# A change to a kernel

A Trainium2 kernel in raw Bass. Each change is traced through the code before it is run; then its result is given, and at the end why.

## The inputs

From the reference program:

~~~python
kernel_name = 'mk_gnn_resnorm_d4_gnn_r32_0ad430'
~~~

The reference program's inputs, by name, type and shape:

~~~text
x: float32 [3125, 128]
src: int32 [53125]
dst: int32 [53125]
edge_attr_20: float32 [53125, 20]
edge_attr_64: float32 [53125, 64]
edge_weight: float32 [53125]
L0_gnn_eps: float32 [4]
L0_gnn_W1: float32 [4, 32, 128]
L0_gnn_b1: float32 [4, 32]
L0_gnn_g1: float32 [4, 32]
L0_gnn_bt1: float32 [4, 32]
L0_gnn_W2: float32 [4, 32, 32]
L0_gnn_b2: float32 [4, 32]
L0_gnn_g2: float32 [4, 32]
L0_gnn_bt2: float32 [4, 32]
L0_gnn_W3: float32 [4, 128, 32]
L0_gnn_b3: float32 [4, 128]
L1_gnn_W1: float32 [128, 320]
L1_gnn_b1: float32 [128]
L1_gnn_W2: float32 [128, 128]
L1_gnn_b2: float32 [128]
L1_gnn_U1: float32 [128, 256]
L1_gnn_c1: float32 [128]
L1_gnn_U2: float32 [128, 128]
L1_gnn_c2: float32 [128]
L2_gnn_W1: float32 [3, 128, 256]
L2_gnn_W2: float32 [3, 256, 128]
L2_gnn_gamma: float32 [3, 256]
L2_gnn_beta: float32 [3, 256]
L2_gnn_t: float32 [3]
L3_gnn_W_in: float32 [128, 128]
L3_gnn_b_in: float32 [128]
L3_gnn_W_f: float32 [128, 20]
L3_gnn_b_f: float32 [128]
L3_gnn_W_out: float32 [128, 128]
L3_gnn_b_out: float32 [128]
~~~

## The kernel

This version passes the check below. Parts that the changes do not touch are left out, as marked.

~~~python
import numpy as np
import concourse.bass as bass
import concourse.mybir as mybir
from contextlib import ExitStack
F32, BF16, F16 = mybir.dt.float32, mybir.dt.bfloat16, mybir.dt.float16
I32, I16 = mybir.dt.int32, mybir.dt.int16
ALU = mybir.AluOpType
ACT = mybir.ActivationFunctionType
AX = mybir.AxisListType
N = 3125
E = 53125
D = 128
P = 125
NT = N // P
NC = E // P
CR = 85
CJ = NC // CR
UH = 3
US = 2 * UH
STEPS = (NC + US - 1) // US
WN = 20
NW = (N + WN - 1) // WN
F = 4
WG = 4
NG = (NW + WG - 1) // WG
WCOLS = NT * WN
WBASE = 512
NKEY = NW + NT
SC = 4
KEPT = 9500
PW = 450
PIECES = [(j, j * PW, min(PW, N - j * PW)) for j in range((N + PW - 1) // PW)]
# ... lines 33 to 35 left out
GL, GH = 4, 32
FE, FR = 64, 20
ROW = 24
ONE_C, RCUT_C, DST_C, SRC_C = 20, 21, 22, 23
AL, AH = 3, 256
EPS_MSG = 1e-7
EPS_BN = 1e-5
EPS_LN = 1e-5
# ... lines 44 to 49 stand in the diff
class Steps:
    def __init__(self, eng, sem, base=0, apart=False):
        self.eng, self.sem, self.base, self.n, self.apart = eng, sem, base, 0, apart
    def __call__(self, ins):
        self.n += 1
        ins.then_inc(self.sem, 1)
        self.eng.wait_ge(self.sem, self.base + self.n)
        if self.apart:
            self.eng.nop(nofuse=True)
class Words:
    def __init__(self, region, at=0, end=None):
        self.region, self.at, self.end = region, at, end or region.shape[1]
    def __call__(self, rows, cols, dt=F32):
        words = cols if dt in (F32, I32) else (cols + 1) // 2
        ap = self.region[:, self.at:self.at + words]
        self.at += words
        assert self.at <= self.end, (self.at, self.end)
        return (ap if dt == F32 else ap.bitcast(dt))[0:rows, 0:cols]
def build(nc, a, out):
    ctx = ExitStack()
    with ctx, nc.allow_non_contiguous_dma(reason="small columns"):
        used, held = {}, []
        def sem(name):
            used[name] = used.get(name, 0) + 1
            held.append(nc.alloc_semaphore(f"{name}_{used[name]}"))
            return held[-1]
# ... lines 76 to 80 left out
        adj_all = ctx.enter_context(nc.sbuf_tensor("adj", [P, NT * N + WN - 5], F16))
        adj = adj_all[:, 0:NT * N].rearrange("p (s n) -> p s n", n=N)
        work = ctx.enter_context(nc.sbuf_tensor("work", [128, 4 * N], F32))
        small = ctx.enter_context(nc.sbuf_tensor("small", [128, 1256], F32))
        ranges = ctx.enter_context(nc.sbuf_tensor("ranges", [1, RW], I32))
        ident = ctx.enter_context(nc.sbuf_tensor("ident", [128, 128], F32))
        pay = ctx.enter_context(nc.sbuf_tensor("pay", [P, 2 * SC * ROW], F32))
        ps = ctx.enter_context(nc.psum_tensor("ps", [128, 8, 512], F32))
        T = [work[:, k * N:(k + 1) * N] for k in range(4)]
        p_rows = nc.dram_tensor("p_rows", (N, D), F32, kind="Internal").ap()
        h_rows = nc.dram_tensor("h_rows", (N, D), F32, kind="Internal").ap()
        edge_rows = nc.dram_tensor("edge_rows", (E, ROW), F32, kind="Internal").ap()
        deg_row = nc.dram_tensor("deg_row", (1, N), F32, kind="Internal").ap()
        places = nc.dram_tensor("places", (P, NC), I32, kind="Internal").ap()
        over_d = nc.dram_tensor("over_d", (NC,), I32, kind="Internal").ap()
        x_kept = nc.dram_tensor("x_kept", (D, N), F32, kind="Internal").ap()
        G = dict(nc=nc, a=a, out=out, sem=sem, adj=adj, adj_all=adj_all, over_d=over_d, adj_words=adj_all[:, :].bitcast(F32), work=work, small=small,
                 ranges=ranges, ident=ident, ps=ps, T=T, p_rows=p_rows, h_rows=h_rows, edge_rows=edge_rows,
                 deg_row=deg_row, x_kept=x_kept, pay=pay, places=places)
# ... lines 100 to 113 left out
def load_range(nc, eng, ranges, row, w, steps, size):
    word = eng.value_load(ranges[0:1, bass.ds(w + NT * row, 1)], min_val=0, max_val=(NC << 8) + steps)
    return nc.s_assert_within(word >> 8, 0, NC), nc.s_assert_within(word & 255, 1, steps)
class Passed:
    def __init__(self, nc, eng, steps):
        self.nc, self.eng, self.top = nc, eng, NT * steps
        self.register = eng.alloc_register(f"steps_{nc.get_next_instruction_name()}")
        eng.reg_mov(self.register, 0)
    def now(self):
        return self.nc.s_assert_within(self.eng.snap(self.register, min_val=1, max_val=self.top), 1, self.top)
    def add(self, steps):
        self.eng.reg_add(self.register, self.register, steps)
def first_of_all(q):
    return isinstance(q, int) and q == 0
MAGIC = 12582912.0
def prepare(G, keep):
    nc, a, sem, work, ranges, ident, ps = (G[k] for k in ("nc", "a", "sem", "work", "ranges", "ident", "ps"))
# ... lines 131 to 133 left out
    ROWS = CJ * P
    o_ = Words(work, 0, KEPT)
    dst_i, src_i = o_(CR, ROWS, I32), o_(CR, ROWS, I32)
# ... lines 137 to 140 left out
    place, earlier, chosen, hot = ([o_(P, n, dt) for _ in range(2)] for n, dt in (
# ... lines 142 to 152 left out
    table, tmp, first, steps_n = w_(1, RW), w_(1, NT), w_(1, NT), w_(1, NT)
    NB = NT + NT % 2
    bin_id, bins = w_(P, NB), w_(1, NB + 1)
    before, rest = w_(P, P, BF16), w_(P, P, BF16)
    ident16 = ident[:, :].bitcast(BF16).rearrange("p (c t) -> p c t", t=2)[0:CR, 0:CR, 1]
    s_rows, s_load, s_const, s_v = sem("rows_loaded"), sem("sources_loaded"), sem("constants_ready"), sem("vector_step")
    s_keys, s_keym, s_hot, s_rank = sem("keys_ready"), sem("keys_reduced"), sem("bin_hot"), sem("bin_ranked")
    s_chosen, s_placed, s_bin, s_scan = sem("chosen"), sem("placed"), sem("bin_end_kept"), sem("bin_scanned")
    s_p, s_early = sem("pool_step"), sem("earlier_edges_read_out")
    s_parts, s_pick, s_moved = sem("row_parts_ready"), sem("picks_ready"), sem("chunks_moved")
    s_out, s_over, s_listed = sem("lows_read_out"), sem("list_ready"), sem("list_written")
    MOVES = [(4 + h, h) for h in range(2)]
    HALF = F * NW // 2
    with nc.Block() as block:
        @block.sync
        def _(eng):
            eng.dma_start(dst_i, a["dst"].rearrange("(r c) -> r c", r=CR)).then_inc(s_rows, 16)
            eng.dma_start(src_i, a["src"].rearrange("(r c) -> r c", r=CR)).then_inc(s_rows, 16)
            eng.dma_start(raw_s, a["src_cols"][:, :]).then_inc(s_load, 16)
            eng.wait_ge(s_over, 1)
            eng.dma_start(over_d.rearrange("(r j) -> r j", r=CR), over_i).then_inc(s_listed, 16)
            eng.wait_ge(s_listed, 16)
# ... lines 175 to 335 left out
            def hots(k, h):
                eng.tensor_scalar(hot[k], hi, bin_id[:, bass.ds(h, 1)], None, ALU.is_equal).then_inc(s_hot, 1)
# ... lines 338 to 370 left out
    nc, sem, work, ps, adj_all, adj, places, over_d = (
        G[k] for k in ("nc", "sem", "work", "ps", "adj_all", "adj", "places", "over_d"))
    key_v, low_v, key_c, low_c, over_n, over, place_i = (keep[k] for k in (
        "key_v", "low_v", "key_c", "low_c", "over_n", "over", "place_i"))
# ... lines 375 to 380 left out
    s_const, s_code, s_used, s_kept = sem("constants_ready"), sem("hots_ready"), sem("hots_used"), sem("window_kept")
    s_over, s_x, s_sum, s_added = sem("list_loaded"), sem("listed_hot"), sem("listed_summed"), sem("listed_added")
    s_place = sem("places_saved")
# ... lines 384 to 394 left out
        def _(eng):
            eng.dma_start(over, over_d.rearrange("(o c) -> o c", o=1)).then_inc(s_over, 16)
            eng.dma_start(places[:, :], place_i).then_inc(s_place, 16)
            eng.wait_ge(s_place, 16)
        @block.gpsimd
        def _(eng):
            imprecise = dict(allow_small_or_imprecise_dtypes=True)
            eng.iota(code, pattern=[[1, WCOLS]], base=0, channel_multiplier=0, **imprecise).then_inc(s_const, 1)
            eng.iota(base_w, pattern=[[WBASE, NW]], base=0, channel_multiplier=0, **imprecise).then_inc(s_const, 1)
            eng.memset(adj_all[:, NT * N:NT * N + WN - 5], 0.0).then_inc(s_const, 1)
            eng.iota(low_iota, pattern=[[1, P]], base=0, channel_multiplier=0, **imprecise).then_inc(s_const, 1)
# ... lines 406 to 467 left out
def gin(G):
    nc, a, sem, small, ident, ps, adj, T = (G[k] for k in ("nc", "a", "sem", "small", "ident", "ps", "adj", "T"))
    s_ = Words(small)
# ... lines 471 to 473 left out
    w1l, w1e, w2l, w3l = s_(D, GH), s_(D, GH), s_(GH, GH), s_(GH, D)
# ... lines 475 to 481 left out
    rest = y_(P, NT * GH).rearrange("p (s c) -> p s c", c=GH)
    X, S, zb, h = T[1], T[2], T[3][0:GH, :], T[2][0:GH, :]
    halves = [(0, 0, 16), (1, 16, NT)]
    s_load, s_merge, s_v = sem("weights_loaded"), sem("merge_ready"), sem("vector_step")
    s_wl, s_xa, s_xv = sem("layer_weights_ready"), sem("x_by_scalar"), sem("x_by_vector")
    s_y, s_hi, s_parts = sem("y_ready"), sem("y_high_ready"), sem("y_parts_ready")
# ... lines 488 to 492 left out
    with nc.Block() as block:
        @block.sync
        def _(eng):
            for dst, src in ((T[0], a["x"]), (w1, a["gin_w1"]), (w2, a["gin_w2"]), (w3, a["gin_w3"]),
                             (b3, a["gin_b3"]),
                             (eps, a["gin_eps"].rearrange("(o l) -> o l", o=1).to_broadcast([D, GL]))):
                eng.dma_start(dst, src).then_inc(s_load, 16)
            for i, name in enumerate(("b1", "g1", "bt1", "b2", "g2", "bt2")):
                eng.dma_start(vec[:, i * GL:(i + 1) * GL], a["gin_" + name]).then_inc(s_load, 16)
# ... lines 502 to 587 left out
        def _(eng):
            eng.wait_ge(s_merge, 1)
            with eng.Fori(0, GL) as l:
# ... lines 591 to 613 left out
                for j, c0, cw in PIECES:
# ... lines 615 to 619 left out
                    eng.matmul(ps[0:GH, j, 0:cw], w1e, X[:, c0:c0 + cw], start=False, stop=True).then_inc(s_z[0], 1)
# ... lines 621 to 627 left out
def layernorm(G, save_degree=False):
    nc, sem, small, ident, ps, T, deg_row = (G[k] for k in ("nc", "sem", "small", "ident", "ps", "T", "deg_row"))
    s_ = Words(small)
    ones, epsc, inv = s_(D, D), s_(D, 1), s_(P, NT)
    groups = [(g, range(4 * g, min(NT, 4 * g + 4))) for g in range((NT + 3) // 4)]
    z, d, sq = T[1], T[2], T[3]
    s_const, s_z, s_mean, s_d, s_sq = (sem(n) for n in ("constants_ready", "residual_added", "mean_ready",
# ... lines 635 to 637 left out
    with nc.Block() as block:
        @block.sync
        def _(eng):
            if save_degree:
                eng.dma_start(deg_row[:, :], T[2][3 * GH:3 * GH + 1, :]).then_inc(s_deg, 16)
                eng.wait_ge(s_deg, 16)
        @block.vector
        def _(eng):
            eng.memset(epsc, EPS_LN)
            eng.memset(ones, 1.0 / D).then_inc(s_const, 1)
# ... lines 648 to 651 left out
            for j, c0, cw in PIECES:
                eng.wait_ge(s_mean, j + 1)
                eng.tensor_tensor(d[:, c0:c0 + cw], z[:, c0:c0 + cw], ps[:, j, 0:cw], ALU.subtract).then_inc(s_d, 1)
# ... lines 655 to 661 left out
        def _(eng):
            eng.wait_ge(s_const, 1)
# ... lines 664 to 672 left out
            for g, tiles in groups:
                for i, s in enumerate(tiles):
                    ins = eng.matmul(ps[:, g, i * P:(i + 1) * P], inv[:, s:s + 1].to_broadcast([P, D]),
                                     ident[0:P, 0:P], start=True, stop=True)
                ins.then_inc(s_spread, 1)
        @block.scalar
        def _(eng):
            for j, c0, cw in PIECES:
                eng.wait_ge(s_d, j + 1)
                eng.activation(sq[:, c0:c0 + cw], d[:, c0:c0 + cw], ACT.Square).then_inc(s_sq, 1)
# ... lines 683 to 942 stand in the diff
        @block.sync
        def _(eng):
            for dst, src in ((w2, a["mlp_w2"]), (u1a, a["mlp_u1a"]), (u1b, a["mlp_u1b"]), (u2, a["mlp_u2"]),
                             (b2, a["mlp_b2"].rearrange("(o c) -> o c", o=1)), (deg, deg_row),
                             (c1, a["mlp_c1"].rearrange("(c o) -> c o", o=1)),
                             (c2, a["mlp_c2"].rearrange("(c o) -> c o", o=1))):
                eng.dma_start(dst, src).then_inc(s_load, 16)
            eng.dma_start(x, x_kept[:, :]).then_inc(s_back, 16)
        @block.tensor
        def _(eng):
            eng.wait_ge(s_load, 128)
            for j, c0, cw in PIECES:
                eng.matmul(ps[:, j, 0:cw], w2, R[:, c0:c0 + cw], start=True, stop=False)
                eng.matmul(ps[:, j, 0:cw], b2, deg[:, c0:c0 + cw], start=False, stop=True).then_inc(s_m, 1)
# ... lines 957 to 961 left out
            for j, c0, cw in PIECES:
                eng.wait_ge(s_uo, j + 1)
                eng.matmul(ps[:, j, 0:cw], u2, R[:, c0:c0 + cw], start=True, stop=True).then_inc(s_o, 1)
        @block.vector
        def _(eng):
            for j, c0, cw in PIECES:
                eng.wait_ge(s_m, j + 1)
                eng.tensor_copy(agg[:, c0:c0 + cw], ps[:, j, 0:cw]).then_inc(s_mo, 1)
            for j, c0, cw in PIECES:
                eng.wait_ge(s_o, j + 1)
                eng.tensor_scalar(out[:, c0:c0 + cw], ps[:, j, 0:cw], c2, None, ALU.add)
        @block.scalar
        def _(eng):
            for j, c0, cw in PIECES:
                eng.wait_ge(s_u, j + 1)
                eng.activation(R[:, c0:c0 + cw], ps[:, j, 0:cw], ACT.Relu, bias=c1).then_inc(s_uo, 1)
def genconv(G):
    nc, a, sem, small, ranges, ident, ps, adj, T, x_kept = (
        G[k] for k in ("nc", "a", "sem", "small", "ranges", "ident", "ps", "adj", "T", "x_kept"))
    pay, places, edge_rows = G["pay"], G["places"], G["edge_rows"]
# ... lines 982 to 984 left out
    s_ = Words(small)
    parts = [s_(P, 3 * D, BF16) for _ in range(2)]
    e = [s_(D, P) for _ in range(2)]
    m, rest = s_(D, P), s_(P, D)
# ... lines 989 to 999 left out
    PAIRS = NC // (2 * SC)
    EACH = PAIRS // AL
    MISC = ps[0:P, 7, 0:D]
    s_saved, s_t, s_w1, s_w2 = sem("x_saved"), sem("t_loaded"), sem("w1_loaded"), sem("w2_loaded")
    s_v, s_spread, s_top, s_band = sem("vector_step"), sem("spread_ready"), sem("spread_reduced"), sem("bands_ready")
    s_z, s_e, s_m, s_f = sem("exponents_ready"), sem("exp_ready"), sem("message_ready"), sem("weighted_ready")
    s_tr, s_hi, s_rest, s_mid, s_parts = (sem(n) for n in ("transposed", "high_ready", "rest_ready", "middle_ready",
# ... lines 1007 to 1012 left out
    s_pay, s_sc = [sem(f"edges_loaded_{b}") for b in "ab"], [sem(f"edges_scattered_{b}") for b in "ab"]
# ... lines 1014 to 1018 left out
    def tiles(eng, body):
# ... lines 1020 to 1228 left out
                        def body(s, k, first, last):
                            high(q, s, k, first)
                            if not last and not (isinstance(s, int) and s >= 23):
                                exponential(q, s + 2, k, False)
# ... lines 1233 to 1271 left out
                        def transpose(s, k):
                            n = r * (2 * NT) + q * NT + s
                            eng.wait_ge(s_e, n + 1) if q == 0 else eng.wait_ge(s_f, r * NT + s + 2)
                            eng.wait_ge(s_parts, n + 1)
                            eng.transpose(MISC, e[k], ident[:, :]).then_inc(s_tr, 1)
# ... lines 1277 to 1324 left out
def interaction(G):
    nc, a, sem, work, small, ranges, ident, ps, T = (
        G[k] for k in ("nc", "a", "sem", "work", "small", "ranges", "ident", "ps", "T"))
# ... lines 1328 to 1330 left out
    HALVES = range(2)
# ... lines 1332 to 1334 left out
    dst_i = free(P, NC + 1, I32)
    groups = [(g, range(4 * g, min(NT, 4 * g + 4))) for g in range((NT + 3) // 4)]
    stage = [free(P, 4 * D) for _ in groups]
    gathered, pre, soft, msg, hot = ([free(P, UH * n) for _ in HALVES] for n in (D, D, D, D, P))
    attr_t = [free(UH * ROW, P) for _ in HALVES]
    attr, rel, rcut = free(P, US * ROW), free(P, US), free(P, US)
    iota, tile_lo, idx = free(P, P), free(P, NT), [free(P, UH, I32) for _ in HALVES]
    b_in, zero, w_f = free(P, D), free(1, D, BF16), free(UH * ROW, UH * D)
    s_ = Words(small)
# ... lines 1344 to 1346 left out
    s_load, s_const, s_er, s_dst = sem("weights_loaded"), sem("constants_ready"), sem("edge_rows_loaded"), sem("dst_ready")
    s_rows, s_h, s_hrow, s_wz = sem("rows_ready"), sem("h_read_out"), sem("h_rows_written"), sem("weights_zeroed")
    s_st, s_rel, s_hot, s_agg = sem("attributes_staged"), sem("places_ready"), sem("hots_ready"), sem("edges_summed")
    s_idx, s_g, s_tr, s_at, s_prod, s_pre, s_min, s_exp, s_ln, s_soft, s_msg = (
        [sem(f"{n}_{h}") for h in "ab"] for n in (
            "index_ready", "rows_gathered", "transposed", "attributes_ready", "filter_product", "filter_read_out",
            "bounded", "exp_ready", "log_ready", "softplus_ready", "message_ready"))
    s_half, s_tile, s_ev = sem("half_ready"), sem("tile_summed"), sem("tile_read_out")
    A_MAX = 40.0
    half = s_(D, 1)
    SUM, PROD, TRANS = ps[:, 7, 0:P], [ps[0:P, h, 0:UH * D] for h in HALVES], [ps[0:UH * ROW, 2 + h, 0:P] for h in HALVES]
    WEIGHTS = 16 * (2 + 2 * UH)
    s_in, s_one = sem("input_weights_loaded"), sem("rows_completed")
    def units(eng, body, first=None, second=None):
        def at(start, u):
            return nc.s_assert_within(start + u * US, 0, NC + 1 - US)
# ... lines 1363 to 1373 left out
        return eng.snap(register, min_val=1, max_val=NT * STEPS)
    with nc.Block() as block:
# ... lines 1376 to 1452 left out
            def hots(q):
                eng.wait_ge(s_agg, q + 1)
                for k in range(US):
                    ins = eng.tensor_scalar(hot[k // UH][:, k % UH * P:(k % UH + 1) * P], iota, rel[:, k:k + 1],
                                            rcut[:, k:k + 1], ALU.is_equal, ALU.mult)
                ins.then_inc(s_hot, 1)
# ... lines 1459 to 1489 left out
        def _(eng):
            eng.wait_ge(s_half, 1)
            def evacuate(w):
                eng.wait_ge(s_tile, w + 1)
                eng.activation(S_late[:, bass.ds(w * P, P)], SUM, ACT.Copy).then_inc(s_ev, 1)
# ... lines 1495 to 1510 left out
        def _(eng):
# ... lines 1512 to 1526 left out
            def closed():
                eng.matmul(SUM[:, 0:1], zero, zero[:, 0:1], start=False, stop=True,
                           skip_group_check=True).then_inc(s_tile, 1)
            def front(q):
                eng.wait_ge(s_st, q + 1)
                for h in HALVES:
                    eng.transpose(TRANS[h], attr[:, h * UH * ROW:(h + 1) * UH * ROW], ident[0:P, 0:P]).then_inc(s_tr[h], 1)
                for h in HALVES:
                    eng.wait_ge(s_at[h], q + 1)
                    eng.wait_ge(s_pre[h], q + 1)
                    eng.matmul(PROD[h], attr_t[h], w_f, start=True, stop=True).then_inc(s_prod[h], 1)
            def totals(q):
                eng.wait_ge(s_hot, q + 1)
# ... lines 1540 to 1545 left out
            def first(w, c, q):
# ... lines 1547 to 1549 left out
            def second(w, c, q):
                front(q)
                eng.wait_ge(s_ev, w + 1)
# ... lines 1553 to 1555 left out
            def body(w, c, q):
                front(q)
                totals(q)
# ... lines 1559 to 1567 left out
        def _(eng):
            for j, c0, cw in PIECES:
                eng.matmul(ps[:, j, 0:cw], w_out, S[:, c0:c0 + cw], start=True, stop=True).then_inc(s_o, 1)
        @block.scalar
        def _(eng):
            for j, c0, cw in PIECES:
                eng.wait_ge(s_m, j + 1)
                eng.activation(e[:, c0:c0 + cw], e[:, c0:c0 + cw], ACT.Exp).then_inc(s_e, 1)
            for j, c0, cw in PIECES:
                eng.wait_ge(s_e, j + 1)
                eng.activation(e[:, c0:c0 + cw], e[:, c0:c0 + cw], ACT.Ln, bias=half, scale=0.5).then_inc(s_l, 1)
# ... lines 1579 to 1589 left out
def store(G):
    nc, sem, T, out = G["nc"], G["sem"], G["T"], G["out"]
    s_out = sem("stored")
    with nc.Block() as block:
        @block.sync
        def _(eng):
            eng.dma_start(out[:, :], T[0]).then_inc(s_out, 16)
            eng.wait_ge(s_out, 16)
# ... lines 1598 to 1608 stand in the diff
             gin_w3=i["L0_gnn_W3"].transpose(2, 0, 1).reshape(GH, GL * D),
             gin_b3=i["L0_gnn_b3"].T, gin_eps=i["L0_gnn_eps"])
    for n in ("b1", "g1", "bt1", "b2", "g2", "bt2"):
        r["gin_" + n] = i["L0_gnn_" + n].T
    w1, u1 = i["L1_gnn_W1"].T, i["L1_gnn_U1"].T
    r.update(mlp_w1a=w1[:D], mlp_w1b=w1[D:2 * D], mlp_w1e=w1[2 * D:], mlp_b1=i["L1_gnn_b1"],
             mlp_w2=i["L1_gnn_W2"].T, mlp_b2=i["L1_gnn_b2"], mlp_u1a=u1[:D], mlp_u1b=u1[D:],
             mlp_c1=i["L1_gnn_c1"], mlp_u2=i["L1_gnn_U2"].T, mlp_c2=i["L1_gnn_c2"])
    gb = np.stack([i["L2_gnn_gamma"].reshape(AL, 2, D), i["L2_gnn_beta"].reshape(AL, 2, D)], axis=1)
    r.update(agg_w1=i["L2_gnn_W1"].transpose(1, 0, 2).reshape(D, AL * AH),
             agg_w2=i["L2_gnn_W2"].reshape(AL * 2, D, D).transpose(1, 0, 2),
             agg_vec=gb.transpose(3, 0, 1, 2).reshape(D, AL * 4), agg_t=i["L2_gnn_t"])
    r.update(int_w_in=i["L3_gnn_W_in"].T, int_b_in=i["L3_gnn_b_in"], int_w_f=i["L3_gnn_W_f"].T,
             int_b_f=i["L3_gnn_b_f"], int_w_out=i["L3_gnn_W_out"].T, int_b_out=i["L3_gnn_b_out"])
    return {k: np.ascontiguousarray(v) for k, v in r.items()}
# ... lines 1624 to 1634 left out
~~~

## The check

Each version is built for the chip and then run in the instruction-level simulator with its race detector on. The run must end, and the outputs must be finite and agree with the reference within bounds. A version can fail by a data race, a semaphore race, a deadlock, NaN or inf, wrong values, a read of memory that it has not written, or a refusal by the build. The simulator fills memory that was never written with NaN and refuses most reads of bytes that still belong to an earlier tile.

## Change 1, to the kernel above

~~~diff
--- before.py
+++ after.py
@@ -44,6 +44,14 @@
 BAND = 64.0
 REACH = 70.0
 LOG2 = float(np.log(2.0))
+EW, PAIR = 128, 2
+PAIRS = -(-E // (PAIR * EW))
+TP = PAIRS // 2
+MW = 64
+MT = -(-N // MW)
+VISITS = PAIRS + MT - 1
+KB, RING, LAG = 4, 4, 2
+assert PAIRS == 2 * TP and VISITS == 256 and N - (MT - 1) * MW < MW
 R_DST, R_SRC, R_BAND = range(3)
 RW = 2 * NT + 6
 assert STEPS < 256
@@ -683,260 +691,300 @@
             eng.wait_ge(s_const, 1)
             eng.wait_ge(s_var, 1)
             eng.activation(inv, ps[0:P, 7, 0:NT], ACT.Sqrt, bias=epsc[0:P, :]).then_inc(s_sd, 1)
-def walk(nc, eng, ranges, row, body, end):
-    def at(start, u):
-        return nc.s_assert_within(start + u * US, 0, NC + 1 - US)
-    passed = Passed(nc, eng, STEPS)
-    start, count = load_range(nc, eng, ranges, row, 0, STEPS, US)
-    body(0, at(start, 0), 0, True)
-    with eng.Fori(1, count) as u:
-        body(0, at(start, u), nc.s_assert_within(u, 1, STEPS), False)
-    passed.add(count)
-    with eng.Fori(1, NT) as w:
-        start, count = load_range(nc, eng, ranges, row, w, STEPS, US)
-        before = passed.now()
-        body(w, at(start, 0), before, True)
-        with eng.Fori(1, count) as u:
-            body(w, at(start, u), before + u, False)
-        passed.add(count)
-    end(passed.now())
 def edge_mlp(G):
-    nc, a, sem, work, small, ranges, ident, ps, T, p_rows, deg_row, x_kept = (
-        G[k] for k in ("nc", "a", "sem", "work", "small", "ranges", "ident", "ps", "T", "p_rows", "deg_row", "x_kept"))
-    x, R = T[0], T[2]
-    gathered = [T[0][0:P, h * UH * D:(h + 1) * UH * D] for h in range(2)]
-    HALVES = range(2)
-    q_rows = work[0:P, 4 * N - NT * D:4 * N].rearrange("p (s c) -> p s c", c=D)
-    r_ = Words(work, N, 2 * N)
-    src_i, dst_f = r_(P, NC + 1, I32), r_(P, NC + 1)
-    row_ring = r_(P, US * D)
-    rows = [row_ring[:, h * UH * D:(h + 1) * UH * D] for h in HALVES]
-    stage = [T[2][0:P, g * 512:(g + 1) * 512] for g in range(5)] + [row_ring[:, 0:512], row_ring[:, 512:640]]
-    hots = r_(P, US * P)
-    hot = [hots[:, h * UH * P:(h + 1) * UH * P] for h in HALVES]
-    dst_i = hots[:, 0:NC].bitcast(I32)
-    setup = Words(small)
-    wa, wb, b1 = setup(D, D), setup(D, D), setup(P, D)
-    hot16 = [r_(P, UH * P, BF16) for _ in HALVES]
-    q_part = [r_(P, D, BF16) for _ in range(3)]
-    tile_lo, iota = r_(P, NT), r_(P, P)
-    idx = [r_(P, UH, I32) for _ in HALVES]
+    nc, a, sem, work, small, ident, ps, T, p_rows, deg_row, x_kept, pay = (
+        G[k] for k in ("nc", "a", "sem", "work", "small", "ident", "ps", "T", "p_rows", "deg_row", "x_kept", "pay"))
+    x = T[0]
+    groups = [(g, range(4 * g, min(NT, 4 * g + 4))) for g in reversed(range((NT + 3) // 4))]
+    quads = [(g, range(4 * g, min(MT, 4 * g + 4))) for g in reversed(range((MT + 3) // 4))]
+    NGR, NQ = len(groups), len(quads)
+    l_ = Words(work)
+    gathered, dst_f = l_(EW, RING * PAIR * D), l_(EW, PAIR * PAIRS)
+    rows = [l_(EW, PAIR * D) for _ in range(2)]
+    kmat = [l_(128, PAIR * EW) for _ in range(KB)]
+    node_id, iota = l_(MW, MT), l_(EW, MW)
+    QW_AT, R_AT = 4 * N - MT * MW - MT * D, 4 * N - MT * MW
+    assert l_.at <= QW_AT
+    qw = work[:, QW_AT:R_AT]
+    qw3 = qw.rearrange("p (w c) -> p w c", c=D)
+    R = work[:, R_AT:4 * N]
+    stage = {g: work[0:P, R_AT + 512 * g:R_AT + 512 * g + len(t) * D] for g, t in groups[1:]}
+    stage[NGR - 1] = pay[0:P, 0:D]
+    HELD = 8
+    h_ = Words(work, QW_AT + 2 * D, QW_AT + HELD * D)
+    passed = h_(TP, 2 * VISITS, BF16)
     s_ = Words(small)
-    attr = [s_(FE, UH * P) for _ in HALVES]
-    zero = small[FE:FE + 1, UH * P:UH * P + D].bitcast(BF16)[:, 0:D]
-    w1e = s_(FE, D)
-    hot_t = [s_(P, UH * P, BF16) for _ in HALVES]
-    groups = [(g, range(4 * g, min(NT, 4 * g + 4))) for g in range((NT + 3) // 4)]
-    s_load, s_const, s_dst = sem("weights_loaded"), sem("constants_ready"), sem("dst_ready")
-    s_rows, s_p, s_q, s_prow = sem("rows_ready"), sem("p_read_out"), sem("q_read_out"), sem("p_rows_written")
-    s_idx, s_g, s_attr, s_h16, s_tr, s_ht, s_h32, s_prod, s_add, s_relu, s_tot = (
-        [sem(f"{n}_{h}") for h in "ab"] for n in (
-            "index_ready", "rows_gathered", "attributes", "hots_ready", "hots_transposed", "hots_t_ready",
-            "hots_widened", "products_ready", "preactivation", "relu_ready", "half_summed"))
-    s_kept, s_split, s_parts = sem("x_kept"), sem("split_step"), sem("q_parts_ready")
-    s_tile, s_ev = sem("tile_summed"), sem("tile_read_out")
-    SUM, PROD = ps[:, 7, 0:P], [ps[0:P, h, 0:UH * D] for h in HALVES]
-    TRANS = [ps[:, 2 + h, :].bitcast(BF16)[0:P, 0:UH * 128].rearrange("p (k e) -> p k e", e=128)[:, :, 0:P]
-             for h in HALVES]
-    ident16 = ident[:, :].bitcast(BF16).rearrange("p (c t) -> p c t", t=2)[0:P, 0:P, 1]
+    src_i = s_(EW, PAIR * PAIRS, I32)
+    hot_all = s_(EW, 2 * PAIR * MW)
+    hot = [hot_all[:, b * PAIR * MW:(b + 1) * PAIR * MW] for b in range(2)]
+    wa, b1 = hot_all[:, 0:D], hot_all[0:MW, 0:D]
+    wb = hot_all[:, D:2 * D]
+    iota_v = s_(TP, VISITS)
+    visit = iota_v[0:1, :].bitcast(I32)
+    done = s_(1, PAIRS, I32)
+    done_f = done.bitcast(F32)
+    tile_lo = s_(EW, MT)
+    last, group_id = s_(TP, 2, I32), s_(TP, 2)
+    last_f = last.bitcast(F32)
+    one16 = s_(TP, 1, BF16)
+    PROD = [ps[0:EW, b, 0:PAIR * D] for b in range(2)]
+    SUM = [ps[:, 4 + b, 0:MW] for b in range(2)]
+    PASSED = ps[0:1, 3, 0:VISITS]
+    s_last, s_w, s_b1, s_kept, s_src, s_dst = (sem(n) for n in (
+        "last_edges_loaded", "weights_loaded", "bias_loaded", "x_kept", "sources_loaded", "targets_loaded"))
+    s_const, s_place, s_qw, s_w1e, s_late = (sem(n) for n in (
+        "constants_ready", "places_ready", "tile_cleared", "w1e_loaded", "late_w1e_loaded"))
+    s_rows, s_p, s_prow, s_qrow, s_q = (sem(n) for n in (
+        "p_product", "p_read_out", "p_rows_written", "q_product", "q_read_out"))
+    s_t, s_pass, s_count, s_tab, s_f, s_clear = (sem(n) for n in (
+        "table_step", "passed_ready", "passed_counted", "visits_ready", "targets_ready", "sums_cleared"))
+    s_km = [sem(f"edges_loaded_{b}") for b in range(KB)]
+    s_g = [sem(f"rows_gathered_{b}") for b in range(RING)]
+    s_ht, s_prod, s_gd, s_add, s_relu, s_hot, s_tot, s_r = (sem(n) for n in (
+        "hots_by_node", "preactivation", "groups_gathered", "rows_added", "relu_ready", "hots_by_edge", "pair_summed",
+        "tile_added"))
+    def pair_of(v):
+        return nc.s_assert_within(v & 255, 0, PAIRS - 1)
+    def tile_of(v):
+        return nc.s_assert_within(v >> 8, 0, MT - 1)
+    def load_visit(eng, v):
+        at = v if isinstance(v, int) else nc.s_assert_within(v, 0, VISITS - 1)
+        return eng.value_load(visit[0:1, bass.ds(at, 1)], min_val=0, max_val=((MT - 1) << 8) + PAIRS - 1)
+    def quads_of(eng, body):
+        body(0, True, False)
+        with eng.Fori(1, VISITS // KB - 1) as i:
+            body(i * KB, False, False)
+        body(VISITS - KB, False, True)
     with nc.Block() as block:
         @block.sync
         def _(eng):
-            for dst, src in ((src_i[:, 0:NC], a["src_cols"]), (dst_i, a["dst_cols"]), (wa, a["mlp_w1a"]),
-                             (wb, a["mlp_w1b"]),
-                             (b1, a["mlp_b1"].rearrange("(o c) -> o c", o=1).to_broadcast([P, D]))):
-                eng.dma_start(dst, src).then_inc(s_load, 16)
-            eng.dma_start(x_kept[:, :], x).then_inc(s_kept, 16)
+            e3 = a["dst_all"][0:PAIR * EW * PAIRS].rearrange("(g e) -> g e", e=PAIR * EW)[:, PAIR * EW - 1:PAIR * EW]
+            eng.dma_start(last, e3.rearrange("(p j) e -> p (j e)", j=2)).then_inc(s_last, 16)
+            eng.dma_start(done, e3.rearrange("g e -> e g")).then_inc(s_last, 16)
+            eng.dma_start(wa, a["mlp_w1a"]).then_inc(s_w, 16)
+            eng.dma_start(wb, a["mlp_w1b"]).then_inc(s_w, 16)
+            eng.dma_start(src_i, a["src_all"]).then_inc(s_src, 16)
+            eng.wait_ge(s_rows, NGR)
+            eng.dma_start(b1, a["mlp_b1"].rearrange("(o c) -> o c", o=1).to_broadcast([MW, D])).then_inc(s_b1, 16)
             p_view = p_rows.rearrange("(s p) c -> p s c", p=P)
-            for g, tiles in groups:
-                eng.wait_ge(s_p, g + 1)
+            for n, (g, tiles) in enumerate(groups):
+                eng.wait_ge(s_p, n + 1)
                 eng.dma_start(p_view[:, tiles[0]:tiles[-1] + 1, :],
                               stage[g].rearrange("p (s c) -> p s c", c=D)).then_inc(s_prow, 16)
-            eng.wait_ge(s_rows, len(groups))
-            eng.wait_ge(s_q, len(groups))
-            eng.dma_start(w1e, a["mlp_w1e"]).then_inc(s_load, 16)
-            def body(w, c, q, opens):
-                for h in HALVES:
-                    if not first_of_all(q):
-                        eng.wait_ge(s_prod[h], q)
-                    eng.dma_start(attr[h], a["edge_attr_64"][:, bass.ds((c + h * UH) * P, UH * P)]).then_inc(s_attr[h], 16)
-            walk(nc, eng, ranges, R_DST, body, lambda q: None)
+            eng.wait_ge(s_qrow, NQ)
+            eng.wait_ge(s_kept, 16)
+            eng.dma_start(dst_f.bitcast(I32), a["dst_cols_all"]).then_inc(s_dst, 16)
+            eng.wait_ge(s_count, 1)
+            eng.dma_start(qw3[FE:128, 0:HELD, :],
+                          a["mlp_w1e"].unsqueeze(1).to_broadcast([FE, HELD, D])).then_inc(s_late, 16)
+            eng.wait_ge(s_tab, 1)
+            def body(v0, first, end):
+                for b in range(KB):
+                    v = v0 + b
+                    g = pair_of(load_visit(eng, v))
+                    eng.wait_ge(s_prod, v + 1)
+                    eng.dma_start(kmat[b][0:MW, :].bitcast(I32),
+                                  a["dst_all"].rearrange("(o e) -> o e", o=1)[:, bass.ds(g * (PAIR * EW), PAIR * EW)]
+                                  .to_broadcast([MW, PAIR * EW])).then_inc(s_km[b], 16)
+                    eng.dma_start(kmat[b][MW:128, :],
+                                  a["edge_attr_64"][:, bass.ds(g * (PAIR * EW), PAIR * EW)]).then_inc(s_km[b], 16)
+            quads_of(eng, body)
         @block.gpsimd
         def _(eng):
             imprecise = dict(allow_small_or_imprecise_dtypes=True)
-            eng.iota(tile_lo, pattern=[[P, NT]], base=0, channel_multiplier=0, **imprecise).then_inc(s_const, 1)
-            eng.iota(iota, pattern=[[1, P]], base=0, channel_multiplier=0, **imprecise).then_inc(s_const, 1)
-            eng.memset(src_i[:, NC:NC + 1], 0)
-            eng.memset(dst_f[:, NC:NC + 1], -1.0).then_inc(s_const, 1)
-            eng.wait_ge(s_load, 96)
-            eng.wait_ge(s_prow, 16 * len(groups))
+            eng.iota(group_id, pattern=[[1, 2]], base=0, channel_multiplier=2, **imprecise).then_inc(s_const, 1)
+            eng.iota(iota_v, pattern=[[1, VISITS]], base=0, channel_multiplier=0, **imprecise).then_inc(s_const, 1)
+            eng.memset(one16, 1.0).then_inc(s_const, 1)
+            eng.iota(tile_lo, pattern=[[MW, MT]], base=0, channel_multiplier=0, **imprecise).then_inc(s_const, 1)
+            eng.memset(qw3[0:MW, MT - 1, :], 0.0).then_inc(s_qw, 1)
+            eng.wait_ge(s_qrow, NQ)
             eng.wait_ge(s_kept, 16)
-            def body(w, c, q, opens):
-                for h in HALVES:
-                    if not first_of_all(q):
-                        eng.wait_ge(s_add[h], q)
+            eng.iota(node_id, pattern=[[MW, MT]], base=0, channel_multiplier=1, **imprecise).then_inc(s_place, 1)
+            eng.iota(iota, pattern=[[1, MW]], base=0, channel_multiplier=0, **imprecise).then_inc(s_place, 1)
+            eng.wait_ge(s_src, 16)
+            eng.wait_ge(s_tab, 1)
+            eng.wait_ge(s_prow, 16 * NGR)
+            for g in range(PAIRS + LAG):
+                if g < PAIRS:
+                    if g >= RING:
+                        n = eng.value_load(done[0:1, g - RING:g - RING + 1], min_val=1, max_val=VISITS)
+                        eng.wait_ge(s_add, nc.s_assert_within(n, 1, VISITS) + 2)
                         eng.nop(nofuse=True)
-                    eng.tensor_copy(idx[h], src_i[:, bass.ds(c + h * UH, UH)]).then_inc(s_idx[h], 1)
-                    eng.wait_ge(s_idx[h], q + 1)
+                    for k in range(PAIR):
+                        at = (g % RING * PAIR + k) * D
+                        c = g * PAIR + k
+                        eng.indirect_dma_start(gathered[:, at:at + D], None, p_rows[:, :],
+                                               bass.IndirectOffsetOnAxis(ap=src_i[:, c:c + 1], axis=0)
+                                               ).then_inc(s_g[g % RING], 16)
+                if g >= LAG:
+                    eng.wait_ge(s_g[(g - LAG) % RING], 16 * PAIR * ((g - LAG) // RING + 1))
+                    eng.nop(nofuse=True).then_inc(s_gd, 1)
+        @block.vector
+        def _(eng):
+            step = Steps(eng, s_t)
+            def tiles_of(out):
+                step(eng.tensor_scalar(out, out, 1.0 / MW, 0.5 / MW - 0.5, ALU.mult, ALU.add))
+                step(eng.tensor_scalar(out, out, MAGIC, -MAGIC, ALU.add, ALU.add))
+            eng.wait_ge(s_last, 32)
+            eng.wait_ge(s_const, 4)
+            step(eng.tensor_copy(last_f, last))
+            tiles_of(last_f)
+            step(eng.tensor_tensor(last_f, last_f, group_id, ALU.add))
+            for j in range(2):
+                ins = eng.tensor_scalar(passed[:, j * VISITS:(j + 1) * VISITS], iota_v, last_f[:, j:j + 1], None,
+                                        ALU.is_gt)
+            ins.then_inc(s_pass, 1)
+            step(eng.tensor_copy(done_f, done))
+            tiles_of(done_f)
+            step(eng.scalar_tensor_tensor(done_f, iota_v[0:1, 0:PAIRS], 1.0, done_f, ALU.add, ALU.add))
+            step(eng.tensor_copy(done, done_f))
+            eng.wait_ge(s_count, 1)
+            step(eng.tensor_scalar(iota_v[0:1, :], iota_v[0:1, :], 256.0, None, ALU.mult))
+            eng.scalar_tensor_tensor(visit, PASSED, -255.0, iota_v[0:1, :], ALU.mult, ALU.add).then_inc(s_tab, 1)
+            eng.wait_ge(s_b1, 16)
+            eng.wait_ge(s_qw, 1)
+            for n, (g, tiles) in enumerate(quads):
+                w0, n_w, tall = tiles[0], len(tiles), min(MW, N - tiles[0] * MW)
+                eng.wait_ge(s_qrow, n + 1)
+                eng.tensor_tensor(qw3[0:tall, w0:w0 + n_w, :],
+                                  ps[0:tall, 4 + g % 4, 0:n_w * D].rearrange("p (s c) -> p s c", c=D),
+                                  b1[0:tall, :].unsqueeze(1).to_broadcast([tall, n_w, D]), ALU.add).then_inc(s_q, 1)
+            eng.wait_ge(s_dst, 16)
+            eng.tensor_copy(dst_f, dst_f.bitcast(I32)).then_inc(s_f, 1)
+            eng.wait_ge(s_prow, 16 * NGR)
+            eng.memset(R, 0.0).then_inc(s_clear, 1)
+            for s in (s_add, s_r):
+                for _ in range(2):
+                    eng.nop(nofuse=True).then_inc(s, 1)
+            eng.wait_ge(s_place, 2)
+            eng.wait_ge(s_tab, 1)
+            eng.wait_ge(s_f, 1)
+            eng.wait_ge(s_q, NQ)
+            eng.wait_ge(s_clear, 1)
+            eng.nop(nofuse=True)
+            def hots(v, b, word, i):
+                g, w = pair_of(word), tile_of(word)
+                eng.wait_ge(s_km[b], i)
+                eng.nop(nofuse=True)
+                eng.tensor_scalar(kmat[b][0:MW, :], kmat[b][0:MW, :].bitcast(I32), node_id[:, bass.ds(w, 1)], None,
+                                  ALU.is_equal).then_inc(s_ht, 1)
+                eng.wait_ge(s_tot, v + 1)
+                eng.nop(nofuse=True)
+                for k in range(PAIR):
+                    ins = eng.tensor_scalar(hot[b % 2][:, k * MW:(k + 1) * MW], iota, tile_lo[:, bass.ds(w, 1)],
+                                            dst_f[:, bass.ds(g * PAIR + k, 1)], ALU.add, ALU.is_equal)
+                ins.then_inc(s_hot, 1)
+            def add(v, b, word):
+                g = pair_of(word)
+                eng.wait_ge(s_gd, g + 1)
+                eng.wait_ge(s_prod, v + KB + 1)
+                eng.wait_ge(s_tot, v + 1)
+                eng.nop(nofuse=True)
+                eng.tensor_tensor(rows[b % 2], PROD[b % 2],
+                                  gathered[:, bass.ds((g & (RING - 1)) * (PAIR * D), PAIR * D)],
+                                  ALU.add).then_inc(s_add, 1)
+            def collect(v, b, word):
+                w = tile_of(word)
+                eng.wait_ge(s_tot, v + 3)
+                eng.wait_ge(s_r, v + 2)
+                eng.nop(nofuse=True)
+                r = R[:, bass.ds(w * MW, MW)]
+                eng.tensor_tensor(r, r, SUM[b % 2], ALU.add).then_inc(s_r, 1)
+            def body(v0, first, end):
+                words = {0: load_visit(eng, v0)}
+                if first:
+                    hots(0, 0, words[0], 32)
+                else:
+                    words[-1] = load_visit(eng, v0 - 1)
+                for b in range(KB):
+                    v = v0 + b
+                    if b < KB - 1 or not end:
+                        words[b + 1] = load_visit(eng, v + 1)
+                        n = (v0 // KB if isinstance(v0, int) else v0 >> 2) + (b + 1) // KB
+                        hots(v + 1, (b + 1) % KB, words[b + 1], n * 32 + 32)
+                    add(v, b, words[b])
+                    if b or not first:
+                        collect(v - 1, (b - 1) % KB, words[b - 1])
+                if end:
+                    collect(VISITS - 1, KB - 1, words[KB - 1])
+            quads_of(eng, body)
+        @block.scalar
+        def _(eng):
+            eng.dma_start(x_kept[:, :], x).then_inc(s_kept, 16)
+            eng.dma_start(qw3[FE:128, HELD:MT, :],
+                          a["mlp_w1e"].unsqueeze(1).to_broadcast([FE, MT - HELD, D])).then_inc(s_w1e, 16)
+            for n, (g, tiles) in enumerate(groups):
+                eng.wait_ge(s_rows, n + 1)
+                eng.activation(stage[g], ps[0:P, g % 4, 0:len(tiles) * D], ACT.Copy).then_inc(s_p, 1)
+            def body(v0, first, end):
+                for b in range(KB):
+                    eng.wait_ge(s_add, v0 + (b + 3))
                     eng.nop(nofuse=True)
-                    for k in range(UH):
-                        eng.indirect_dma_start(gathered[h][:, k * D:(k + 1) * D], None, p_rows[:, :],
-                                               bass.IndirectOffsetOnAxis(ap=idx[h][:, k:k + 1], axis=0)
-                                               ).then_inc(s_g[h], 16)
-            walk(nc, eng, ranges, R_DST, body, lambda q: None)
-        @block.vector
-        def _(eng):
-            eng.wait_ge(s_load, 80)
-            eng.tensor_copy(dst_f[:, 0:NC], dst_i).then_inc(s_dst, 1)
-            for g, tiles in groups:
-                n = len(tiles)
-                eng.wait_ge(s_rows, g + 1)
-                eng.tensor_tensor(q_rows[:, tiles[0]:tiles[-1] + 1, :],
-                                  ps[0:P, 4 + g % 4, 0:n * D].rearrange("p (s c) -> p s c", c=D),
-                                  b1.unsqueeze(1).to_broadcast([P, n, D]), ALU.add).then_inc(s_q, 1)
-            eng.wait_ge(s_dst, 1)
-            eng.wait_ge(s_q, len(groups))
-            eng.memset(zero, 0.0).then_inc(s_const, 1)
-            eng.wait_ge(s_const, 4)
-            def hots_of(w, c, q, h):
-                if not first_of_all(q):
-                    eng.wait_ge(s_tr[h], q)
-                    eng.wait_ge(s_h32[h], q)
-                for k in range(UH):
-                    ins = eng.tensor_scalar(hot16[h][:, k * P:(k + 1) * P], iota, tile_lo[:, bass.ds(w, 1)],
-                                            dst_f[:, bass.ds(c + h * UH + k, 1)], ALU.add, ALU.is_equal)
-                ins.then_inc(s_h16[h], 1)
-            def add(n, h):
-                eng.wait_ge(s_prod[h], n)
-                eng.wait_ge(s_g[h], n * (16 * UH))
-                if h == 1 or not isinstance(n, int):
-                    eng.wait_ge(s_tot[h], n - 1 + h)
-                eng.tensor_tensor(rows[h], PROD[h], gathered[h], ALU.add).then_inc(s_add[h], 1)
-            def split(w, q):
-                rest = q_rows[:, bass.ds(w, 1), :].rearrange("p o c -> p (o c)")
-                if not first_of_all(q):
-                    for h in HALVES:
-                        eng.wait_ge(s_prod[h], q)
-                    eng.nop(nofuse=True)
-                for k in range(2):
-                    eng.tensor_copy(q_part[k], rest).then_inc(s_split, 1)
-                    eng.wait_ge(s_split, w * 4 + 2 * k + 1)
-                    eng.tensor_tensor(rest, rest, q_part[k], ALU.subtract).then_inc(s_split, 1)
-                    eng.wait_ge(s_split, w * 4 + 2 * k + 2)
-                    eng.nop(nofuse=True)
-                eng.tensor_copy(q_part[2], rest).then_inc(s_parts, 1)
-            def transposed(q, h):
-                eng.wait_ge(s_tr[h], q + 1)
-                if not first_of_all(q):
-                    eng.wait_ge(s_prod[h], q)
-                eng.tensor_copy(hot_t[h].rearrange("p (k e) -> p k e", e=P), TRANS[h]).then_inc(s_ht[h], 1)
-            def body(w, c, q, opens):
-                for h in HALVES:
-                    hots_of(w, c, q, h)
-                if not first_of_all(q):
-                    add(q, 1)
-                if opens:
-                    split(w, q)
-                for h in HALVES:
-                    transposed(q, h)
-                add(q + 1, 0)
-            walk(nc, eng, ranges, R_DST, body, lambda q: add(q, 1))
-        @block.scalar
-        def _(eng):
-            for g, tiles in groups:
-                eng.wait_ge(s_rows, g + 1)
-                eng.activation(stage[g], ps[0:P, g % 4, 0:len(tiles) * D], ACT.Copy).then_inc(s_p, 1)
-            eng.wait_ge(s_dst, 1)
-            def relu(n, h):
-                eng.wait_ge(s_add[h], n)
-                eng.activation(rows[h], rows[h], ACT.Relu).then_inc(s_relu[h], 1)
-            def widen(q, h):
-                eng.wait_ge(s_h16[h], q + 1)
-                if h == 1 or not first_of_all(q):
-                    eng.wait_ge(s_tot[h], q + h)
-                eng.activation(hot[h], hot16[h], ACT.Copy).then_inc(s_h32[h], 1)
-            def evacuate(w):
-                eng.wait_ge(s_tile, w)
-                at = nc.s_assert_within(w * P - P, 0, N - P) if not isinstance(w, int) else w * P - P
-                eng.activation(R[:, bass.ds(at, P)], SUM, ACT.Copy).then_inc(s_ev, 1)
-            def body(w, c, q, opens):
-                if not first_of_all(q):
-                    relu(q, 1)
-                widen(q, 0)
-                if opens and not first_of_all(q):
-                    evacuate(w)
-                widen(q, 1)
-                relu(q + 1, 0)
-            walk(nc, eng, ranges, R_DST, body, lambda q: relu(q, 1))
-            evacuate(NT)
+                    eng.activation(rows[b % 2], rows[b % 2], ACT.Relu).then_inc(s_relu, 1)
+            quads_of(eng, body)
         @block.tensor
         def _(eng):
-            eng.wait_ge(s_load, 80)
-            for g, tiles in groups:
-                if g >= 4:
-                    eng.wait_ge(s_p, g - 3)
-                    eng.wait_ge(s_q, g - 3)
-                for b, w in ((g % 4, wa), (4 + g % 4, wb)):
-                    for i, s in enumerate(tiles):
-                        ins = eng.matmul(ps[0:P, b, i * D:(i + 1) * D], x[:, s * P:(s + 1) * P], w,
-                                         start=True, stop=True)
+            eng.wait_ge(s_w, 32)
+            for n, (g, tiles) in enumerate(groups):
+                if n >= 4:
+                    eng.wait_ge(s_p, n - 3)
+                for i, s in enumerate(tiles):
+                    ins = eng.matmul(ps[0:P, g % 4, i * D:(i + 1) * D], x[:, s * P:(s + 1) * P], wa, start=True, stop=True)
                 ins.then_inc(s_rows, 1)
-            eng.wait_ge(s_p, len(groups))
-            eng.wait_ge(s_q, len(groups))
-            eng.wait_ge(s_const, 4)
-            eng.wait_ge(s_load, 96)
-            eng.nop(nofuse=True).then_inc(s_tot[1], 1)
-            def boundary(start):
-                n = P if start else 1
-                return eng.matmul(SUM[:, 0:n], zero, zero[:, 0:n], start=start, stop=not start, skip_group_check=True)
-            def products(q, h):
-                eng.wait_ge(s_ht[h], q + 1)
-                if not first_of_all(q):
-                    eng.wait_ge(s_add[h], q)
-                eng.wait_ge(s_attr[h], q * 16 + 16)
-                for k in range(UH):
-                    out = PROD[h][:, k * D:(k + 1) * D]
-                    for part in q_part:
-                        eng.matmul(out, hot_t[h][:, k * P:(k + 1) * P], part, start=part is q_part[0], stop=False)
-                    ins = eng.matmul(out, attr[h][:, k * P:(k + 1) * P], w1e, start=False, stop=True)
-                ins.then_inc(s_prod[h], 1)
-            def total(n, h):
-                eng.wait_ge(s_h32[h], n)
-                eng.wait_ge(s_relu[h], n)
-                for k in range(UH):
-                    ins = eng.matmul(SUM, rows[h][:, k * D:(k + 1) * D], hot[h][:, k * P:(k + 1) * P],
-                                     start=False, stop=False, skip_group_check=True)
-                ins.then_inc(s_tot[h], 1)
-            def body(w, c, q, opens):
-                for h in HALVES:
-                    eng.wait_ge(s_h16[h], q + 1)
-                    if not first_of_all(q):
-                        eng.wait_ge(s_ht[h], q)
-                    for k in range(UH):
-                        ins = eng.transpose(TRANS[h][:, k, :], hot16[h][:, k * P:(k + 1) * P], ident16)
-                    ins.then_inc(s_tr[h], 1)
-                if not first_of_all(q):
-                    total(q, 1)
-                    if opens:
-                        boundary(False).then_inc(s_tile, 1)
-                if opens:
-                    eng.wait_ge(s_parts, w + 1)
-                products(q, 0)
-                products(q, 1)
-                if opens:
-                    if not first_of_all(q):
-                        eng.wait_ge(s_ev, w)
-                        eng.nop(nofuse=True)
-                    boundary(True)
-                total(q + 1, 0)
-            def end(q):
-                total(q, 1)
-                boundary(False).then_inc(s_tile, 1)
-            walk(nc, eng, ranges, R_DST, body, end)
+            for n, (g, tiles) in enumerate(quads):
+                if n >= 4:
+                    eng.wait_ge(s_q, n - 3)
+                if n == 4:
+                    eng.wait_ge(s_p, NGR)
+                    eng.wait_ge(s_pass, 1)
+                    for j in range(2):
+                        tall = TP - j
+                        ins = eng.matmul(PASSED, one16[0:tall, :], passed[0:tall, j * VISITS:(j + 1) * VISITS],
+                                         start=j == 0, stop=j == 1)
+                    ins.then_inc(s_count, 1)
+                for i, w in enumerate(tiles):
+                    tall = min(MW, N - w * MW)
+                    ins = eng.matmul(ps[0:tall, 4 + g % 4, i * D:(i + 1) * D], x[:, w * MW:w * MW + tall], wb,
+                                     start=True, stop=True)
+                ins.then_inc(s_qrow, 1)
+            for s, n in ((s_prod, KB), (s_tot, 2)):
+                for _ in range(n):
+                    eng.nop(nofuse=True).then_inc(s, 1)
+            eng.wait_ge(s_q, NQ)
+            eng.wait_ge(s_w1e, 16)
+            eng.wait_ge(s_late, 16)
+            eng.wait_ge(s_tab, 1)
+            eng.nop(nofuse=True)
+            def products(v, b):
+                w = tile_of(load_visit(eng, v))
+                eng.wait_ge(s_ht, v + 1)
+                eng.wait_ge(s_add, v + 1)
+                eng.nop(nofuse=True)
+                for k in range(PAIR):
+                    ins = eng.matmul(PROD[b % 2][:, k * D:(k + 1) * D], kmat[b][:, k * EW:(k + 1) * EW],
+                                     qw[:, bass.ds(w * D, D)], start=True, stop=True)
+                ins.then_inc(s_prod, 1)
+            def total(v, b):
+                eng.wait_ge(s_hot, v + 1)
+                eng.wait_ge(s_relu, v + 1)
+                eng.wait_ge(s_r, v + 1)
+                eng.nop(nofuse=True)
+                for k in range(PAIR):
+                    ins = eng.matmul(SUM[b % 2], rows[b % 2][:, k * D:(k + 1) * D], hot[b % 2][:, k * MW:(k + 1) * MW],
+                                     start=k == 0, stop=k == PAIR - 1)
+                ins.then_inc(s_tot, 1)
+            def body(v0, first, end):
+                if first:
+                    products(0, 0)
+                for b in range(KB):
+                    if b < KB - 1 or not end:
+                        products(v0 + b + 1, (b + 1) % KB)
+                    total(v0 + b, b)
+            quads_of(eng, body)
     n_ = Words(small)
     w2, u1a, u1b, u2 = (n_(D, D) for _ in range(4))
     b2, c1, c2 = n_(1, D), n_(D, 1), n_(D, 1)
-    deg, agg, out = T[3][0:1, :], T[1], T[1]
+    deg, agg, out = T[1][0:1, :], T[1], T[1]
     s_load, s_back, s_m, s_mo = (sem(n) for n in ("weights_loaded", "x_back", "messages_ready", "messages_read_out"))
     s_u, s_uo, s_o = sem("hidden_ready"), sem("hidden_read_out"), sem("update_ready")
     with nc.Block() as block:
@@ -1598,11 +1646,15 @@
 def layout(inputs):
     i = {k: np.asarray(v) for k, v in inputs.items()}
     cols = lambda v: v.reshape(NC, P).T
-    spare = lambda v: np.concatenate([v, np.zeros((v.shape[0], (STEPS * US - NC) * P), v.dtype)], axis=1)
+    over = PAIRS * PAIR * EW - E
+    spare = lambda v: np.concatenate([v, np.zeros((v.shape[0], over), v.dtype)], axis=1)
+    src_all = np.concatenate([i["src"], np.zeros(over, np.int32)]).astype(np.int32)
+    dst_all = np.concatenate([i["dst"], np.full(over, N, np.int32)]).astype(np.int32)
     bits = lambda v: v.astype(np.int32, copy=False).view(np.float32)[:, None]
     w = i["edge_weight"][:, None]
     pay = np.concatenate([i["edge_attr_20"], np.zeros_like(w), w, bits(i["dst"]), bits(i["src"])], axis=1)
     r = dict(x=i["x"].T, src=i["src"], dst=i["dst"], src_cols=cols(i["src"]), dst_cols=cols(i["dst"]),
+             src_all=src_all.reshape(-1, EW).T, dst_cols_all=dst_all.reshape(-1, EW).T, dst_all=dst_all,
              edge_pay=pay, edge_attr_64=spare(i["edge_attr_64"].T),
              gin_w1=i["L0_gnn_W1"].transpose(2, 0, 1).reshape(D, GL * GH),
              gin_w2=i["L0_gnn_W2"].transpose(2, 0, 1).reshape(GH, GL * GH),
~~~

### Trace

1. Hunks in order.
 - Constants: PAIRS = ceil(53125/256) = 208, TP = 104, MT = ceil(3125/64) = 49, VISITS = 256, KB = RING = 4, LAG = 2.
 - `walk` is removed and `edge_mlp` is rewritten. `work` is cut into gathered, dst_f, rows, kmat, node_id, iota, qw and R; `small` into src_i, hot_all, iota_v, done, tile_lo, last, group_id and one16. PSUM banks 0-3 take the P products, bank 3 later PASSED, banks 4-7 the Q products. There is a new semaphore set.
 - `deg` moves to T[1].
 - `layout` gains src_all, dst_all and dst_cols_all, and pads edge_attr_64 to 53248 columns.

2. Constants. 208 = 2·104, 208 + 49 − 1 = 256, and 3125 − 3072 = 53 < 64, so the assert holds.

3. Space.
 - `work`: 1024 + 416 + 512 + 1024 + 49 + 64 = 3089 words. QW_AT = 12500 − 3136 − 6272 = 3092, so `assert l_.at <= QW_AT` holds with three words spare.
 - R starts at 9364.
 - `small`: 416 + 256 + 256 + 208 + 49 + 2 + 2 + 1 = 1190 of 1256 words.
 - `passed` takes 256 words from 3348 to 3604, under its end of 4116.

4. Does qw overlap x? T[0] is words 0 to 3124 and qw tile 0 starts at 3092, so 33 words overlap. The x_kept DMA on the scalar queue reads them. The vector's write of quad 0 waits on `s_b1`, `s_qw` and `s_qrow`, and none of these is reached from `s_kept`. The sync and gpsimd queues do wait on s_kept, but only on paths that the vector meets after that write. This is a possible race; whether the run gets so far depends on the steps below.

5. P products, groups 6, 5, 4, 3, 2, 1, 0.
 - Banks are 2, 1, 0, 3, 2, 1, 0. At n = 4 the tensor engine waits s_p ≥ 1, which the scalar's read-out of group 6 from bank 2 gives.
 - `stage` for g = 5 ends at R_AT + 3072, inside R; g = 6 goes to pay.
 - The b1 load overwrites wa only after `eng.wait_ge(s_rows, NGR)`, with NGR = 7. These all proceed.

6. Table setup on the vector engine.
 - s_last reaches 32 from two DMAs. s_const reaches 4 from three iotas and one memset on gpsimd.
 - `last_f` and `done_f` are converted in place under Steps waits.
 - `passed` halves are written and `s_pass` rises to 1. Nothing blocks up to `step(eng.tensor_copy(done, done_f))`. The next vector line is `eng.wait_ge(s_count, 1)`.

7. Who raises s_count? Only the tensor engine, in the quads loop under `if n == 4:`, with `ins.then_inc(s_count, 1)` on the PASSED matmul. Quads run g = 12, 11, ..., 0, so n = 0 to 3 fill banks 4, 7, 6, 5 with no wait, and s_qrow becomes 4.

8. The trip n = 4, g = 8, bank 4, line by line.
 - First comes `if n >= 4: eng.wait_ge(s_q, n - 3)`, which is s_q ≥ 1.
 - Only then comes `if n == 4:`, with the waits on s_p = 7 and s_pass = 1 and the matmuls that raise s_count.
 So the tensor engine needs s_q ≥ 1 before it can raise s_count.

9. Who raises s_q? Its only `then_inc` is in the vector's loop `for n, (g, tiles) in enumerate(quads)`, on the tensor_tensor into qw3. That loop stands after `eng.wait_ge(s_count, 1)`, after the table instruction that raises s_tab, and after the s_b1 and s_qw waits. The priming loops do not help: the vector's nops raise s_add and s_r, and the tensor's nops raise s_prod and s_tot. Neither touches s_q.

10. Could either queue pass its wait? Each engine has one instruction stream, and a semaphore wait stops it in program order. The reordering that the Trainium skill (TensorE: Matmul & The Clock Gate) allows on the tensor engine is only LDWEIGHTS pulled ahead of matmuls; matmuls themselves stay in program order. So the PASSED matmul cannot go before the s_q wait. With s_count = 0 and s_q = 0:
 - tensor waits s_q ≥ 1, held by vector;
 - vector waits s_count ≥ 1, held by tensor.
 This cycle is closed, whatever the timing.

11. The other queues then stop too. Sync waits `s_qrow, NQ` = 13 with the value at 4, and gpsimd waits the same. Scalar finishes its seven copies and waits s_add ≥ 3, which stays at 0 because the vector's priming nops are never reached.

12. Is anything faulty met before that point?
 - The gpsimd memset of tile 48 writes words 9236 to 9363, below R_AT and clear of `stage`.
 - The w1e DMA writes partitions 64-127 of tiles 8 to 48, words 4116 on, clear of x and of the memset's partitions 0-63. `passed` ends at 3604, clear of it.
 - The x_kept read and the P and Q matmuls only read T[0].
 - PASSED is never written. Bank 3 is read out by the scalar only.
 - Operands: bf16 matmul with K = 104 and 103, output [1, 256] fp32 in one bank; the vector's only PSUM input there is PASSED. No engine or memory rule is broken.

13. The main loop, briefly. Products run one visit ahead. s_prod is primed by 4 and s_tot, s_add and s_r by 2 each, which matches the waits' offsets (v + KB + 1, v + 3). The gather ring waits for s_add ≥ done + 2. No further cycle shows, but none of this is reached.

14. The later MLP block: `deg` shares T[1] with agg. Piece j of agg is written only after s_m j + 1, when the matmul that read deg's piece j is complete. This closes.

15. Weighing. The race of step 4 needs the vector to reach quad n = 12, and it never passes its s_count wait, so it is not met. The cycle between `eng.wait_ge(s_q, n - 3)` at n = 4 and the vector's `eng.wait_ge(s_count, 1)` is certain on every schedule. The forecast is that the run stops with instructions waiting on each other for ever.

Verdict before the run: it deadlocks (chance of passing: 3 in 100).

### Result

The version deadlocked.

~~~text
DeadlockException: Deadlock detected!
simulate(): machine quiescent with 7 timeline(s) still parked — deadlock:
  Core 0: PE waits for DVE, DVE waits for PE.
  The program has branches, so an instruction said to be still to come may never run.
  Core 0: PE is stuck at I-8007 (EventSemaphore, just before kernel.py:942): q_read_out_1 (Sem115) is 0 and must be >= 1. DVE I-6746 (TensorTensor, kernel.py:849) would add 1, but comes 3 instructions after I-6740, where DVE is stuck; 12 more instructions would add to it.
  Core 0: DVE is stuck at I-6740 (TensorScalarPtr, kernel.py:842): passed_counted_1 (Sem118) is 0 and must be >= 1. PE I-8009 (Matmult, kernel.py:942) would add 1, but comes 2 instructions after I-8007, where PE is stuck.
  Core 0: SP is stuck at I-2087 (EventSemaphore, just before kernel.py:776): q_product_1 (Sem114) is 4 and must be >= 13. PE I-8013 (Matmult, kernel.py:947) would add 1, but comes 6 instructions after I-8007, where PE is stuck; 8 more instructions would add to it.
  Core 0: ACT is stuck at I-7909 (EventSemaphore, just before kernel.py:923): rows_added_1 (Sem133) is 0 and must be >= 3. DVE I-6775 (EventSemaphore, just after kernel.py:855) would add 1, but comes 18 instructions after I-6740, where DVE is stuck; 13 more instructions would add to it.
  Core 0: PL is stuck at I-2393 (EventSemaphore, just before kernel.py:802): q_product_1 (Sem114) is 4 and must be >= 13. PE I-8013 (Matmult, kernel.py:947) would add 1, but comes 6 instructions after I-8007, where PE is stuck; 8 more instructions would add to it.
~~~

## Trying a fix

Steps 8 to 10 found it: PE I-8007 is the `q_read_out_1` wait at n = 4, DVE I-6740 the `passed_counted_1` wait. The repair puts the PASSED matmuls ahead of that wait. The missing `s_kept` order of step 4, now reachable, is mended too.

~~~diff
--- before.py
+++ after.py
@@ -844,4 +844,5 @@
             eng.wait_ge(s_b1, 16)
             eng.wait_ge(s_qw, 1)
+            eng.wait_ge(s_kept, 16)
             for n, (g, tiles) in enumerate(quads):
                 w0, n_w, tall = tiles[0], len(tiles), min(MW, N - tiles[0] * MW)
@@ -933,6 +934,4 @@
                 ins.then_inc(s_rows, 1)
             for n, (g, tiles) in enumerate(quads):
-                if n >= 4:
-                    eng.wait_ge(s_q, n - 3)
                 if n == 4:
                     eng.wait_ge(s_p, NGR)
@@ -943,4 +942,6 @@
                                          start=j == 0, stop=j == 1)
                     ins.then_inc(s_count, 1)
+                if n >= 4:
+                    eng.wait_ge(s_q, n - 3)
                 for i, w in enumerate(tiles):
                     tall = min(MW, N - w * MW)
~~~

The PASSED matmuls now need only `s_p` at 7 and `s_pass` at 1, both raised without `s_q`, and bank 3 is read out by then. Bank 4 is still guarded by the `s_q` wait before its reuse. The `s_kept` wait depends on a DMA that waits for nothing, so it adds no cycle. The visit table and the main loop now run for the first time; their counts close on paper, but a race or a wrong value there remains the main risk. Chance of passing: 77 in 100.

The patched version passed the check.

The run confirms that both waits are now met and that the visit table and the main loop complete with correct outputs; the patched version was not run on a chip. The patch cures the cycle and keeps the whole change. Its `s_kept` wait stands before all 13 quads though only g = 0 overlaps `x`, so the other twelve are ordered after the save without need; a wait before that quad alone would do. Neither hunk was tested alone.

## Why change 1 failed

The rule comes from the code and the Trainium skill's big-picture page: each engine has its own instruction stream, and they synchronise only through semaphores. An increment that stands behind a wait that is never met in its own stream therefore never comes. A chip would hang in the same way (not run).

Before the change this cycle was absent. Apart from `s_load`, the vector's Q loop waited only for `s_rows` at g + 1 on trip g, and the tensor engine raised that count after waiting for `s_q` at no more than g − 3, which the vector's earlier trips give.

The second rule is for step 4: a compute engine's write over bytes that a DMA reads must be ordered after that DMA is complete, for example by a wait for that DMA's full count, on the writing engine or on one that it has waited for. Before the change `q_rows` began at word 4·3125 − 25·128 = 9300, clear of T[0], and gpsimd waited on `s_kept` before it gathered rows into T[0].

The trace in hindsight. The forecast was right. Steps 8 and 9 decided it, and step 11's values (s_qrow 4, s_add 0) are the ones in the message.

The second fault, in step 4, was not met by the failing run, since the vector engine never reached quad n = 12. The code supports it: tile 0 overlaps 33 words that the x_kept DMA reads. The patched version orders that write with `eng.wait_ge(s_kept, 16)`. The race itself was never seen in a run, because no version ran with the cycle cured and this wait missing. The pass bears out step 13: the main loop had no further cycle.

To carry over. When a one-off block is placed in one trip of a producer loop, list the loop's own waits in front of it on that trip, and check that the engine waiting for the block's increment does not raise those semaphores only later in its own stream.
